# A change to a kernel

A Trainium2 kernel in Tile. Each change is traced through the code before it is run; then its result is given, and at the end why.

## The inputs

From the reference program:

~~~python
kernel_name = 'mk_conv_preact_d4_conv_nchw64_5f0d38'
~~~

The reference program's inputs, by name, type and shape:

~~~text
x: float32 [8, 64, 128, 128]
L0_conv_wh: float32 [18, 64, 1, 15]
L0_conv_bh: float32 [18]
L0_conv_wv: float32 [18, 64, 15, 1]
L0_conv_bv: float32 [18]
L0_conv_wm: float32 [9, 64, 3, 3]
L0_conv_bm: float32 [9]
L0_conv_wd: float32 [64, 64, 3, 3]
L0_conv_gamma: float32 [64]
L0_conv_beta: float32 [64]
L1_conv_weight: float32 [64, 64, 3, 3]
L2_conv_ln1_g: float32 [2, 64]
L2_conv_ln1_b: float32 [2, 64]
L2_conv_lam_re: float32 [2, 64]
L2_conv_lam_im: float32 [2, 64]
L2_conv_B_re: float32 [2, 64, 64]
L2_conv_B_im: float32 [2, 64, 64]
L2_conv_C_re: float32 [2, 64, 128]
L2_conv_C_im: float32 [2, 64, 128]
L2_conv_D: float32 [2, 64]
L2_conv_log_step: float32 [2, 64]
L2_conv_ln2_g: float32 [2, 64]
L2_conv_ln2_b: float32 [2, 64]
L2_conv_ff_enc: float32 [2, 64, 64]
L2_conv_ff_dec: float32 [2, 64, 64]
L2_conv_fusion_w: float32 [64, 128]
L2_conv_fusion_b: float32 [64]
L3_conv_wd: float32 [64, 64, 4, 4]
L3_conv_bd: float32 [64]
L3_conv_bnd_g: float32 [64]
L3_conv_bnd_b: float32 [64]
L3_conv_bnd_m: float32 [64]
L3_conv_bnd_v: float32 [64]
L3_conv_w1: float32 [64, 128, 3, 3]
L3_conv_b1: float32 [64]
L3_conv_bn1_g: float32 [64]
L3_conv_bn1_b: float32 [64]
L3_conv_bn1_m: float32 [64]
L3_conv_bn1_v: float32 [64]
L3_conv_wa: float32 [64, 64, 1, 1]
L3_conv_bna_g: float32 [64]
L3_conv_bna_b: float32 [64]
L3_conv_bna_m: float32 [64]
L3_conv_bna_v: float32 [64]
~~~

## The kernel

This version passes the check below. Parts that the changes do not touch are left out, as marked.

~~~python
import math
from contextlib import ExitStack
from itertools import chain
import concourse.bass as bass
import concourse.tile as tile
from concourse import mybir
from concourse._compat import with_exitstack
F32 = mybir.dt.float32
I32 = mybir.dt.int32
AF = mybir.ActivationFunctionType
ALU = mybir.AluOpType
PSUM = bass.MemoryType.PSUM
DRAM = bass.MemoryType.DRAM
P = 128
C = 64
H = 128
HW = H * H
CH = 512
# ... lines 19 to 23 left out
NS = 64
T = 4
NB = 256
NG = HW // (T * NB)
MAT, COS, SIN, ROT, DEC = 0, T * P, T * P + NB + 1, T * P + 2 * NB + 2, T * P + 2 * NB + 2 + P
# ... lines 29 to 33 left out
BIG = 3.0e38
class Net:
    def __init__(self, tc, ctx, ins, out):
        self.tc, self.nc, self.ins = tc, tc.nc, ins
        x = ins["x"]
        self.nb = x.shape[0]
        self.npair = self.nb // 2
        self.x = x.rearrange("b c h w -> (b c) (h w)")
        self.out = out.rearrange("b c h w -> (b c) (h w)")
        self.const = ctx.enter_context(tc.tile_pool(name="const", bufs=1))
        self.dram = ctx.enter_context(tc.tile_pool(name="dram", bufs=1, space=DRAM))
# ... lines 45 to 62 left out
        with self.tc.tile_pool(name="setup", bufs=1) as sp:
            pid = self.iota(sp, "pid", [(0, 1)], mult=1)
            col = self.iota(sp, "col", [(1, P)])
            self.ident = const.tile([P, P], F32, name="ident")
# ... lines 67 to 77 left out
            mean = sp.tile([P, P], F32, name="mean")
# ... lines 79 to 86 left out
        to = ve if len(v.shape) == 2 else ve.rearrange("p (a b c) -> p a b c", b=v.shape[2], c=v.shape[3])
# ... lines 88 to 94 left out
        for _ in range(3):
# ... lines 96 to 116 left out
        mv = pool.tile([P, 2], F32, tag=tag + "_mv", name=tag + "_mv")
# ... lines 118 to 128 left out
    def block_diag(self, pool, name, src, taps, outs):
        t = pool.tile([P, taps, 2, outs], F32, name=name)
        self.nc.gpsimd.memset(t, 0.0)
        for i in range(2):
            self.nc.sync.dma_start(t[i * C : (i + 1) * C, :, i, :], src)
        return t.rearrange("p t i o -> p t (i o)")
    def run(self):
        tc = self.tc
        with tc.tile_pool(name="keep", bufs=1) as self.keep:
            with tc.tile_pool(name="ystat", bufs=1) as sp:
                self.ystat = sp.tile([P, self.npair * NCH, 6], F32, name="ystat")
                self.deform()
                with tc.tile_pool(name="bn0_ps", bufs=1, space=PSUM) as psum:
                    self.setup_deform(psum)
            self.rest()
    def deform(self):
        tc, nc, ins = self.tc, self.nc, self.ins
# ... lines 146 to 149 left out
        at = {t: n for n, t in enumerate(taps)}
        with ExitStack() as ctx:
# ... lines 152 to 155 left out
            bias = cp.tile([54, 1], F32, name="bias")
            tables = [[self.dram.tile([CELL, LINE, PW], F32, name=f"table{s}{i}") for i in range(2)] for s in range(min(2, self.npair))]
            wd = cp.tile([P, 5, C], F32, name="wd")
# ... lines 159 to 183 left out
                    xs = kept[n] if n in kept else xp.tile([P, 2048], F32, tag="xs", name=f"xs{p}_{n}")
# ... lines 185 to 200 left out
                            xf = kept[g // 4] if held else xp.tile([P, 2048], F32, tag="xs", name=f"xt{p}_{g}")
# ... lines 202 to 205 left out
                        tp = ps_t.tile([P, 4, 2, C], F32, tag="tp", name=f"tp{p}_{g}")
# ... lines 207 to 220 left out
            def offsets(p, e):
# ... lines 222 to 227 left out
                off = offp.tile([P, 3, 8, 18], F32, tag="off", name=f"off{p}_{e}")
                for g in (2 * e, 2 * e + 1):
                    po = ps_conv.tile([54, 4, H], F32, tag="po", name=f"po{p}_{g}")
# ... lines 231 to 248 left out
                    tp = ps_t.tile([P, 4, 3, 18], F32, tag="tp", name=f"to{p}_{g}")
# ... lines 250 to 255 left out
            def positions(p, e, off):
                n = 8 * 18
                h0 = 8 * e
                pos = op.tile([P, 2, n], F32, tag="pos", name=f"pos{p}_{e}")
                cell = op.tile([P, 2, n], F32, tag="cell", name=f"cell{p}_{e}")
                up = op.tile([P, 2, n], F32, tag="up", name=f"up{p}_{e}")
# ... lines 262 to 286 left out
                mask = o[:, 2]
# ... lines 288 to 292 left out
                def weights(quarter):
                    at = slice(36 * quarter, 36 * quarter + 36)
# ... lines 295 to 301 left out
            def sample(p, g, table, idx, work):
                yp = ps_y.tile([P, CH], F32, tag="yp", name=f"yp{p}_{g}")
# ... lines 304 to 306 left out
                for m in range(4):
                    wts = ring[:, (2 * (NCH * p + g) + m // 2) % 3].rearrange("p n b a -> p n (b a)")
                    for i in range(2):
# ... lines 310 to 312 left out
                        for k in range(9):
                            at = (g % 2) * 72 + n0 + k
# ... lines 315 to 330 left out
                        sp = ps_s.tile([P, 4, P], F32, tag="sp", name=f"sp{p}_{g}_{i}_{m}")
# ... lines 332 to 340 left out
                for j in range(5):
                    for i in range(2):
                        rows, src = (half[i], tail) if j == 4 else (slice(0, P), st[i][:, j, :])
# ... lines 344 to 351 left out
            with tc.tile_pool(name="a_first", bufs=1) as fp:
                kept = {n: fp.tile([P, 2048], F32, name=f"kept{n}") for n in range(4, 8)}
                run(statistics(0, kept))
                with tc.tile_pool(name="a_setup", bufs=1) as sp:
                    whv = sp.tile([P, 2, 15, 2, 9], F32, name="whv")
                    wmm = sp.tile([P, 9, 9], F32, name="wmm")
                    for i in range(2):
                        rows = slice(i * C, (i + 1) * C)
# ... lines 360 to 362 left out
                    for i in range(2):
                        rows = slice(i * C, (i + 1) * C)
# ... lines 365 to 373 left out
                    for d in range(2):
                        for i in range(2):
                            to = slice(18 * d + 9 * i, 18 * d + 9 * i + 9)
# ... lines 377 to 383 left out
                    for table in (t for pair in tables for t in pair):
# ... lines 385 to 388 left out
                        for r0, r1 in ((1, CELL - 1 - 1), (CELL - 2, CELL - 1)):
                            nc.scalar.dma_start(flat[r0:r1, 0 : 2 * PW], zeros[0 : r1 - r0, :])
                            nc.scalar.dma_start(flat[r0:r1, (LINE - 2) * PW :], zeros[0 : r1 - r0, :])
                wt = wt.rearrange("p t d i k -> p t (d i k)")
                nc.sync.dma_start(wd[:, 0:4, :], ins["wd"][0:512].rearrange("(j p) o -> p j o", p=P))
                for i in range(2):
                    nc.sync.dma_start(wd[half[i], 4, :], ins["wd"][512:576])
                run(fill(0, kept))
            run(offsets(0, 0))
            for p in range(self.npair):
                more = p + 1 < self.npair
# ... lines 400 to 402 left out
                for e in range(NCH // 2):
# ... lines 404 to 406 left out
                    near = offsets(*nxt) if nxt[0] < self.npair else iter(())
                    idx, weights = ready.pop((p, e))
# ... lines 409 to 421 left out
    def rest(self):
        tc, nc = self.tc, self.nc
        with ExitStack() as ctx:
            pool = lambda name, bufs, **kw: ctx.enter_context(tc.tile_pool(name=name, bufs=bufs, **kw))
            self.big = pool("b_big", 1)
            self.small = pool("b_small", 2)
            self.tables = pool("b_tables", 2)
            self.ps = pool("b_ps", 2, space=PSUM)
            self.ps1 = pool("b_ps1", 1, space=PSUM)
            self.back = [[self.dram.tile([P, 2, NB], F32, name=f"back{d}_{g}") for g in range(NG)] for d in range(2)]
            rooms = [self.big.tile([P, ROOM], F32, name=f"room{k}") for k in range(2)]
            image = lambda t: t[:, 0:HW].rearrange("p (h w) -> p h w", h=H)
            aside = iter(())
            with tc.tile_pool(name="b_first", bufs=6) as wp:
                first = self.finish_deform(0, image(rooms[0]), lambda n: wp.tile([P, 1024], F32, tag="y", name=f"yr0_{n}"))
                for _ in first:
                    pass
            for p in range(self.npair):
                now, other = rooms[p % 2], rooms[(p + 1) % 2]
# ... lines 441 to 448 stand in the diff
        nc, ins, keep = self.nc, self.ins, self.keep
        gamma = self.vec(keep, "gamma", ins["gamma"])
        beta = self.vec(keep, "beta", ins["beta"])
        mv = keep.tile([P, 2], F32, name="bn0_mv")
        nc.vector.bn_aggr(mv, self.ystat)
        gm, gv = self.pooled(keep, psum, "small", mv, self.halfmean, "bn0")
        r = self.rsqrt(keep, gv, 1, EPS, "bn0")
        self.bn0_scale = keep.tile([P, 1], F32, name="bn0_scale")
        nc.vector.tensor_mul(self.bn0_scale, r, gamma)
        t = keep.tile([P, 1], F32, name="bn0_t")
        nc.vector.tensor_mul(t, gm, self.bn0_scale)
        self.bn0_bias = keep.tile([P, 1], F32, name="bn0_bias")
        nc.vector.tensor_sub(self.bn0_bias, beta, t)
    def setup(self, psum, ptag):
        self.state_tab = [self.dram.tile([P, NSTATE], F32, name=f"state_tab{d}") for d in range(2)]
        self.out_tab = [self.dram.tile([P, NOUT], F32, name=f"out_tab{d}") for d in range(2)]
        yield from self.setup_scan(psum, ptag)
        yield from self.setup_nearest()
    def finish_deform(self, p, a, room):
        nc = self.nc
        af = a.rearrange("p h w -> p (h w)")
        st = self.small.tile([P, NCH, 6], F32, tag="st", name=f"gn1_st{p}")
        y = None
        for n in range(17):
            if y is not None:
                s = slice((n - 1) * 1024, n * 1024)
                nc.scalar.activation(y, y, AF.Relu, bias=self.bn0_bias, scale=self.bn0_scale)
                (nc.vector, nc.gpsimd)[n % 2].tensor_add(af[:, s], af[:, s], y)
                for m in (2 * n - 2, 2 * n - 1):
                    nc.vector.bn_stats(st[:, m, :], af[:, m * CH : (m + 1) * CH])
            if n < 16:
                s = slice(n * 1024, (n + 1) * 1024)
                y = room(n)
                nc.sync.dma_start(y, self.y[p][:, s])
                nc.sync.dma_start(af[:, s], self.x[p * P : (p + 1) * P, s])
            yield
        self.gn1 = self.groupnorm(self.small, self.ps1, "small", st, "gn1")
    def pieces(self, p, a, wp):
        nc = self.nc
        af = a.rearrange("p h w -> p (h w)")
        st = self.gn1_st = self.small.tile([P, NCH, 6], F32, tag="st", name=f"gn1_st{p}")
        rooms = {}
        def piece(n):
            s = slice(n * 1024, (n + 1) * 1024)
            def load():
                if n == 1:
                    rooms["spare"] = self.tables.tile([P, NSTATE], F32, tag="tabs", name=f"spare{p}")
                if n % 2:
                    rooms[n] = rooms["spare"][:, 0:1024]
                else:
                    rooms[n] = wp.tile([P, 2, 2, NB], F32, tag="inb", name=f"yr{p}_{n}", bufs=1).rearrange("p i h m -> p (i h m)")
                nc.sync.dma_start(rooms[n], self.y[p][:, s])
                nc.sync.dma_start(af[:, s], self.x[p * P : (p + 1) * P, s])
            def relu():
                nc.scalar.activation(rooms[n], rooms[n], AF.Relu, bias=self.bn0_bias, scale=self.bn0_scale)
            def join():
                nc.gpsimd.tensor_add(af[:, s], af[:, s], rooms[n])
# ... lines 506 to 510 left out
    def conv3x3(self, p, a, room, r, nb, aside):
        nc, src = self.nc, self.ins["l1_w"]
        st = self.small.tile([P, NCH, 6], F32, tag="st", name=f"gn2_st{p}")
        two = room.rearrange("p (i n w) -> p i n w", i=2, w=H)
        half = [slice(0, C), slice(C, P)]
        with self.tc.tile_pool(name=f"b_conv{p}", bufs=1) as cp, self.tc.tile_pool(name=f"b_conv2_{p}", bufs=2) as wp:
            w = cp.tile([P, 2, 2, 3, C], F32, name=f"l1_w{p}")
            nc.gpsimd.memset(w, 0.0)
            for e in range(2):
                for n in range(2):
                    for h in range(2):
                        dy = 2 * n - 1 + h - e
# ... lines 523 to 526 left out
            for n in range(16):
                t = wp.tile([P, 2, 4, H], F32, tag="t", name=f"nx{p}_{n}")
                rows = a[:, 8 * n : 8 * n + 8, :].rearrange("p (m e) w -> p e m w", e=2)
# ... lines 530 to 533 left out
            for n in range(0, H // 2, 4):
                for e in range(2):
                    po = self.ps.tile([P, 4, H], F32, tag="b", name=f"c1_{p}_{n}_{e}")
                    calls = []
                    for dx in (0, -1, 1):
                        c0, c1 = max(0, -dx), min(H, H - dx)
# ... lines 540 to 544 left out
                    rows = a[:, 2 * n : 2 * n + 8, :].rearrange("p (m e) w -> p e m w", e=2)[:, e]
# ... lines 546 to 571 left out
    def setup_scan(self, pp, ptag):
        tc, nc, ins, keep = self.tc, self.nc, self.ins, self.keep
        self.dirs = []
        with tc.tile_pool(name="b_scan_setup", bufs=1) as sp:
# ... lines 576 to 653 left out
            for d in range(2):
# ... lines 655 to 666 left out
                while n < NB:
                    c1, s1 = cs[:, n - 1 : n], sn[:, n - 1 : n]
# ... lines 669 to 680 left out
                u_, v_ = (sp.tile([P, 2, C], F32, tag=f"b{k}", name=f"b{k}_{d}") for k in "uv")
# ... lines 682 to 695 left out
                for k in range(T):
# ... lines 697 to 699 left out
                    tp = pp.tile([P, P], F32, tag=ptag, name=f"tp{k}_{d}")
                    nc.tensor.transpose(tp, m, eye)
                    for f, j in ((0, T - 1 - k), (1, k)):
                        half = slice(j % 2 * C, j % 2 * C + C)
# ... lines 704 to 708 left out
                for f in range(2):
                    rows = slice(f * NS, (f + 1) * NS)
                    c1 = sp.tile([P, C], F32, tag="c1", name=f"c1_{d}{f}")
# ... lines 712 to 722 left out
                    for k in range(1, T + 1):
                        t3 = sp.tile([P, C], F32, tag="t3", name=f"t3_{d}{f}{k}")
                        nc.vector.tensor_scalar(t3, c2, qim[:, k, one], None, ALU.mult)
                        at = T - k if f else k - 1
# ... lines 727 to 778 left out
    def scan_layer(self, p, a, b, r, nb):
        tc, nc = self.tc, self.nc
        st = self.small.tile([P, NCH, 6], F32, tag="st", name=f"gn3_st{p}")
        with tc.tile_pool(name=f"b_scan{p}", bufs=2) as wp:
            ways = [Scan(self, wp, p, d, a, b, st) for d in (1, 0)]
            Norm(self, wp, ways[0], r, nb).run()
            more = p + 1 < self.npair
            Turns(self, ways, self.pieces(p + 1, b, wp) if more else None).run()
            if more:
                self.gn1 = self.groupnorm(self.small, self.ps1, "small", self.gn1_st, "gn1")
        r, nb = self.groupnorm(self.small, self.ps1, "small", st, "gn3")
        nc.vector.scalar_tensor_tensor(nb, self.bias, r, nb, ALU.mult, ALU.add)
        norm = self.small.tile([P, 2], F32, tag="norm", name=f"norm{p}")
        nc.vector.tensor_copy(norm[:, 0:1], r)
        nc.vector.tensor_copy(norm[:, 1:2], nb)
        return norm
    S = H // 4
    L = S * S
    BAND = 3 * P
    def batchnorm(self, name, b=None):
        nc, ins, keep = self.nc, self.ins, self.keep
        g, o, m, v = (self.vec(keep, f"{name}_{k}", ins[f"{name}_{k}"]) for k in "gbmv")
        r = self.rsqrt(keep, v, 1, EPS, name)
        scale = keep.tile([P, 1], F32, name=f"{name}_scale")
        nc.vector.tensor_mul(scale, g, r)
        t = keep.tile([P, 1], F32, name=f"{name}_t")
        if b is None:
# ... lines 806 to 808 left out
        off = keep.tile([P, 1], F32, name=f"{name}_off")
        nc.vector.scalar_tensor_tensor(off, t, scale, o, ALU.mult, ALU.add)
        return scale, off
    def setup_nearest(self):
        nc, ins, keep = self.nc, self.ins, self.keep
        self.bnd = self.batchnorm("bnd", "bd")
        self.bn1 = self.batchnorm("bn1", "b1")
        self.bna = self.batchnorm("bna")
        yield
        self.window_tab = self.dram.tile([P, self.BAND], F32, name="window_tab")
        with self.tc.tile_pool(name="b_window", bufs=1) as sp:
            row = self.part_bits(sp, "win_r", ALU.logical_shift_right, 5)
            col = self.part_bits(sp, "win_c", ALU.bitwise_and, self.S - 1)
            w, t = (sp.tile([P, 12, self.S], F32, name=f"win_{n}") for n in "wt")
            for out, pattern, base, mine in ((w, [(1, 12), (0, self.S)], -4, row), (t, [(0, 12), (1, self.S)], 0, col)):
# ... lines 824 to 830 left out
            yield
    def quarter(self, sp, p, src, norm, x1):
        nc, S = self.nc, self.S
        half = [slice(0, C), slice(C, P)]
        with self.tc.tile_pool(name=f"b_down{p}", bufs=1) as wp, self.tc.tile_pool(name=f"b_down2_{p}", bufs=3) as yp:
            wd = wp.tile([P, 2, 4, C], F32, name=f"l3_wd{p}")
            taps = self.ins["l3_wd"].rearrange("c (m e g) o -> c e m g o", m=2, e=2)
            norms = wp.tile([P, 2, 2], F32, name=f"norms{p}")
            for e in range(2):
                for m in range(2):
                    nc.scalar.dma_start(wd[half[e], m], taps[:, e, m])
# ... lines 842 to 897 stand in the diff
                        nc.tensor.transpose(tp[:, k, :], x1f[:, (4 * m + k) * P : (4 * m + k + 1) * P], self.ident)
                    nc.vector.tensor_copy(xt[:, 4 * m : 4 * m + 4, :], tp)
# ... lines 900 to 937 stand in the diff
            att = sp.tile([P, 1], F32, name=f"att{p}")
            nc.scalar.activation(att, pa, AF.Sigmoid, bias=self.bna[1], scale=self.bna[0])
            with tc.tile_pool(name=f"b_up{p}", bufs=2) as wp:
                phases = [(-1, 0.375, 0.625), (-1, 0.125, 0.875), (1, 0.125, 0.875), (1, 0.375, 0.625)]
                wide = wp.tile([P, S, S + 2], F32, name=f"wide{p}", bufs=1)
                nc.vector.tensor_scalar(wide[:, :, 1 : S + 1], feat, att, self.bias, ALU.mult, ALU.add)
# ... lines 944 to 985 stand in the diff
        ninth = wp.tile([P, 8], F32, tag="ninth", name=f"ninth{tag}")
# ... lines 987 to 1005 stand in the diff
    def __init__(self, net, wp, p, d, a, b, st):
        self.net, self.nc, self.wp, self.p, self.d, self.a, self.b, self.st = net, net.nc, wp, p, d, a, b, st
        self.w = net.dirs[d]
        self.tabs = net.tables.tile([P, NSTATE], F32, tag="tabs", name=f"tabs{p}_{d}")
        self.nc.sync.dma_start(self.tabs, net.state_tab[d])
    def blocks(self, t, g):
        if self.d:
            return t[:, :, 8 * g : 8 * g + 8].rearrange("p (m j) w -> p j w m", j=T)
        return t[:, 8 * g : 8 * g + 8, :].rearrange("p h (m j) -> p j h m", j=T)
    def both(self, at):
        return self.tabs[:, at : at + NB].unsqueeze(1).to_broadcast([P, 2, NB])
    def name(self, what, f, g):
        return f"{what}{self.p}_{self.d}{f}_{g}"
    def swap(self, to, src):
        for h in range(2):
            self.nc.scalar.copy(to[h * NS : (h + 1) * NS], src[(1 - h) * NS : (2 - h) * NS])
    def stage(self, f, g, tag):
        return self.wp.tile([P, 2, 2, NB], F32, tag=tag, name=self.name("fx", f, g), bufs=1)
    def half(self, c, f, g, e, tag="fx"):
# ... lines 1025 to 1027 left out
    def normed(self, g, fx, e):
        src = self.blocks(self.b, g)[:, e::2]
        self.nc.scalar.activation(fx[:, e].rearrange("p h (o m) -> p h o m", m=self.INNER), src, AF.Identity, bias=self.w["ln1_b"], scale=self.w["ln1_g"])
    def sent(self, f, g, fx, tag):
        bufs = 1 if tag == "inb" else 3
# ... lines 1033 to 1037 left out
    def driven(self, f, g, fx, tag):
        pv = self.net.ps.tile([P, 2, NB], F32, tag=tag, name=self.name("pv", f, g))
        for h in range(2):
            at = MAT + (2 * f + h) * P
            self.nc.tensor.matmul(pv, lhsT=self.tabs[:, at : at + P], rhs=fx[:, :, h, :], start=h == 0, stop=h == 1)
        return pv
    def turned(self, f, g, src, tag):
        pt = self.net.ps.tile([P, 2, NB], F32, tag=tag, name=self.name("pt", f, g))
        self.swap(pt, src)
        return pt
    def times(self, f, g, src, at, tag):
        bufs = 2 if tag == "u" else 1
        o = self.wp.tile([P, 2, NB], F32, tag=tag, name=self.name(f"u{tag}", f, g), bufs=bufs)
        self.nc.vector.tensor_mul(o, src[:, :, ::-1] if f else src, self.both(at + 1))
        return o
    def handed(self, f, g, last, ptag):
        pn = self.net.ps1.tile([P, 2], F32, tag=ptag, name=self.name("pn", f, g))
        self.nc.tensor.matmul(pn, lhsT=self.tabs[:, ROT : ROT + P], rhs=last[:, :, NB], start=True, stop=True)
        return pn
    def begun(self, f, g, pn, ztag):
        z = self.wp.tile([P, 2, NB + 1], F32, tag=ztag, name=self.name("z", f, g), bufs=1 if ztag == "zbk" else 2)
        if pn is None:
# ... lines 1060 to 1077 left out
        t = self.wp.tile([P, 2, NB], F32, tag=tag, name=self.name("xt", f, g), bufs=1)
# ... lines 1079 to 1086 left out
        for n, (lt, mv) in enumerate(calls):
# ... lines 1088 to 1093 left out
    def mixed(self, g, h, hs, tag):
        nc = self.nc
        pc = [self.net.ps.tile([P, 4, 2, C], F32, tag=tag, name=self.name(f"pc{e}", h, g)) for e in range(2)]
        for m in range(2):
            for i in range(2):
                for e in range(2):
                    rows = slice(e * C, (e + 1) * C)
# ... lines 1101 to 1120 left out
        for _ in range(3):
# ... lines 1122 to 1125 left out
    def scaled(self, h, ms, y):
        scale = y[:, 8 * h : 8 * h + 8].rearrange("p (q e) -> p e q", e=2).unsqueeze(3).to_broadcast([P, 2, 4, C])
        self.nc.gpsimd.tensor_mul(ms, ms, scale)
    def flipped(self, g, h, ms, tag):
        tp = self.net.ps1.tile([P, 2, NB], F32, tag=tag, name=self.name("tp", h, g))
# ... lines 1131 to 1134 left out
    def added(self, g, h, tp):
        at = self.blocks(self.a, g)[:, 2 * h : 2 * h + 2]
        self.nc.vector.tensor_add(at, at, tp.rearrange("p j (o m) -> p j o m", m=self.INNER))
    def kept(self, g):
        s = slice(8 * g, 8 * g + 8)
        self.nc.sync.dma_start(self.net.y[self.p].rearrange("p (h w) -> p h w", w=H)[:, s], self.a[:, s])
# ... lines 1141 to 1150 left out
class Norm:
# ... lines 1152 to 1162 left out
        self.net, self.nc, self.wp, self.way, self.plan = net, nc, wp, way, []
# ... lines 1164 to 1166 left out
        pn = net.ps1.tile([P, 1], F32, tag="small", name=f"cn{way.p}")
# ... lines 1168 to 1170 left out
    def step(self, k):
        net, nc, wp, n = self.net, self.nc, self.wp, NCH // 4 - 1 - k
# ... lines 1173 to 1176 left out
        def put(what, fn, key=None):
            def do():
                x = fn()
                if key:
                    c[key] = x
            self.plan.append((k * self.STEP + self.PLAN[what], len(self.plan), do))
# ... lines 1183 to 1190 left out
        def copied(m):
            src = split(c[f"pc{m}"])
# ... lines 1193 to 1201 left out
            vs = wp.tile([P, CH], F32, tag=("h0", "h1")[k % 2], name=f"{self.name}_vs{n}", bufs=1)
# ... lines 1203 to 1233 left out
        def put(what, fn, key=None):
            def do():
                x = fn()
                if key:
                    c[key] = x
            self.plan.append((n // 2 * self.STEP + self.PLAN[f"{what}_{n % 2}"], len(self.plan), do))
# ... lines 1240 to 1246 left out
        put("uv", lambda: nc.gpsimd.tensor_add(c["u"], c["u"], c["v"]))
# ... lines 1248 to 1262 left out
class Turns:
# ... lines 1264 to 1270 left out
    ALONE = dict(
# ... lines 1272 to 1274 left out
        pc1=17.727, sq1=22.251, var1=27.038, ms1=31.892, tp1=35.793, add1=38.391, root=29.231, store=56.437, stats=67.821, load=-28.051, relu=15.088,
# ... lines 1276 to 1278 left out
    def __init__(self, net, ways, follow):
        self.net, self.ways, self.follow, self.plan = net, ways, follow, []
        self.made = {}
    def at(self, G, what, fn, late=0.0):
        long, short = self.LENGTH
        t = (self.BESIDE, self.ALONE)[G >= NG][what]
        self.plan.append((min(G, NG) * long + max(0, G - NG) * short + t + late, len(self.plan), fn))
    def group(self, w, g):
# ... lines 1287 to 1289 left out
        def put(what, fn, key=None):
            def do():
                r = fn()
                if key:
                    c[key] = r
            self.at(G, what, do)
        put("fx0", lambda: s.half(c, 0, g, 0))
        put("fx1", lambda: s.half(c, 0, g, 1))
# ... lines 1298 to 1303 left out
        put("uv", lambda: nc.gpsimd.tensor_add(c["u"], c["u"], c["v"]))
        if last is not None:
            put("pn", lambda: s.handed(0, g, last["z"], "bs"), "pn")
# ... lines 1307 to 1310 left out
        put("xmb", lambda: s.rotated(1, g, c["zb"]), "x1")
        put("xm", lambda: s.rotated(0, g, c["z"]), "x0")
        put("xtb", lambda: s.crossed(1, g, c["zbt"], "xt"), "xtb")
        put("xt", lambda: s.crossed(0, g, c["zt"], "v"), "xt0")
        put("xsb", lambda: nc.gpsimd.tensor_sub(c["x1"][1], c["x1"][1], c["xtb"]))
        put("xs", lambda: nc.gpsimd.tensor_sub(c["x0"][1], c["x0"][1], c["xt0"]))
        xs = lambda: [(1, c["x1"][0]), (0, c["x0"][0])]
        bits = self.bits[:, 16 + 48 * (G % 4) : 64 + 48 * (G % 4)]
        put("pya", lambda: s.products(g, 0, None, c["in"], xs(), True), "py0")
        put("pyb", lambda: s.products(g, 1, None, None, xs(), True), "py1")
        put("pyc", lambda: s.products(g, 1, c["py1"], c["in"], [], False))
        for h in range(2):
            adds = nc.gpsimd if h and not alone else nc.vector
            put(f"gelu{h}", lambda h=h: s.hidden(g, h, c[f"py{h}"]), f"hs{h}")
            put(f"sum{h}", lambda h=h, adds=adds: adds.tensor_add(c[f"hs{h}"], c[f"hs{h}"], c["in"][:, :, h, :]))
            put(f"pc{h}", lambda h=h: s.mixed(g, h, c[f"hs{h}"], "y" if h and not alone else "x"), f"pc{h}")
            put(f"sq{h}", lambda h=h: s.emptied(g, h, c[f"pc{h}"]), f"sq{h}")
            put(f"var{h}", lambda h=h: s.variance(h, c[f"sq{h}"][0], bits))
            put(f"ms{h}", lambda h=h: s.scaled(h, c[f"sq{h}"][1], c["y"]))
            put(f"tp{h}", lambda h=h: s.flipped(g, h, c[f"sq{h}"][1], "bs"), f"tp{h}")
# ... lines 1331 to 1337 stand in the diff
        c, last = {}, self.made.get(("b", n - 1))
        self.made["b", n] = c
        def put(what, fn, key=None):
            def do():
                r = fn()
                if key:
                    c[key] = r
            self.at(n, what, do)
        put("fxb0", lambda: s.half(c, 1, g, 0))
        put("fxb1", lambda: s.half(c, 1, g, 1))
        put("sendb", lambda: s.sent(1, g, c["fx"], "inb"), "in")
# ... lines 1349 to 1351 left out
        put("vb", lambda: s.times(1, g, c["pt"], SIN, "xt"), "v")
        put("uvb", lambda: nc.gpsimd.tensor_add(c["u"], c["u"], c["v"]))
        if last is not None:
            put("pnb", lambda: s.handed(1, g, last["z"], "bs"), "pn")
# ... lines 1356 to 1358 left out
    def run(self):
        first, second = self.ways
        first.tables()
        first.matrix()
        self.bits = self.net.ps1.tile([P, 2 * NB], F32, tag="small", name=f"bits{first.p}")
        for w, way in enumerate(self.ways):
# ... lines 1365 to 1370 left out
        self.at(NG - 1, "pyc", second.tables, 0.001)
        self.at(NG - 1, "pc1", second.matrix, 0.001)
        if self.follow:
            for n in range(NG):
                for what, fn in zip(("load", "relu", "join", "sums"), self.follow(n)):
                    self.at(NG + n, what, fn)
        with self.net.tc.manual_schedule():
            for _, _, do in sorted(self.plan, key=lambda x: x[:2]):
# ... lines 1379 to 1383 left out
def layouts(i):
    l0, l1, l2, l3 = ({k[len(f"L{n}_conv_") :]: v for k, v in i.items() if k.startswith(f"L{n}_conv_")} for n in range(4))
    d = {"x": i["x"]}
    d["wh"] = l0["wh"][:, :, 0, :].reshape(9, 2, C, 15).transpose(2, 3, 1, 0)
    d["wv"] = l0["wv"][:, :, :, 0].reshape(9, 2, C, 15).transpose(2, 3, 1, 0)
    d["bh"], d["bv"] = l0["bh"].reshape(9, 2).T, l0["bv"].reshape(9, 2).T
    d["wm"], d["bm"] = l0["wm"].transpose(1, 2, 3, 0).reshape(C, 9, 9), l0["bm"]
    d["wd"] = l0["wd"].transpose(2, 3, 1, 0).reshape(9 * C, C)
    d["gamma"], d["beta"] = l0["gamma"], l0["beta"]
    d["l1_w"] = l1["weight"].transpose(1, 2, 3, 0).reshape(C, 9, C)
# ... lines 1394 to 1404 left out
def kernel(**inputs):
# ... lines 1406 to 1410 left out
    ins = {k: nc.dram_tensor(f"in_{k}_dram", v.shape, mybir.dt.from_np(v.dtype), kind="ExternalInput").ap() for k, v in arrays.items()}
# ... lines 1412 to 1416 left out
~~~

## The check

Each version is built for the chip and then run in the instruction-level simulator with its race detector on. The run must end, and the outputs must be finite and agree with the reference within bounds. A version can fail by a data race, a semaphore race, a deadlock, NaN or inf, wrong values, a read of memory that it has not written, or a refusal by the build. The simulator fills memory that was never written with NaN and refuses most reads of bytes that still belong to an earlier tile. Tile gives a tile its slot at its first write; tiles of one tag take their slots in the order in which the code first writes them, while other ready work may be reordered; a deadlock over slots is found when the kernel is built.

## Change 1, to the kernel above

~~~diff
--- before.py
+++ after.py
@@ -441,8 +441,7 @@
                 a, b = image(now), image(other)
                 r, nb = self.conv3x3(p, a, other, *self.gn1, aside)
                 norm = self.scan_layer(p, a, b, r, nb)
-                af = now[:, 0:HW]
-                aside = self.neighbours(p, self.y[p] if p + 1 < self.npair else af, norm)
+                aside = self.neighbours(p, None if p + 1 < self.npair else now[:, 0:HW], norm)
             for _ in aside:
                 pass
     def setup_deform(self, psum):
@@ -842,56 +841,108 @@
                 for i in range(2):
                     nc.scalar.dma_start(norms[half[e], i], norm[half[i]])
             wd = wd.rearrange("p m g o -> p (m g) o")
-            pb = self.ps1.tile([P, 1], F32, tag="small", name=f"pb{p}")
-            for t in range(8):
-                for i in range(2):
-                    nc.tensor.matmul(pb[half[i], :], lhsT=wd[:, t, :], rhs=norms[:, i, 1:2], start=t == 0, stop=t == 7)
-            off = wp.tile([P, 1], F32, name=f"l3_off{p}")
-            nc.vector.scalar_tensor_tensor(off, pb, self.bnd[0], self.bnd[1], ALU.mult, ALU.add)
+            rows = src.rearrange("p (u e w) -> p e u w", e=2, w=H)
+            loaded = []
+            def load(n):
+                y = yp.tile([P, 2, 8, H], F32, tag="y", name=f"yq{p}_{n}")
+                for e in range(2):
+                    for i in range(2):
+                        nc.scalar.dma_start(y[half[e], i], rows[half[i], e, 8 * n : 8 * n + 8, :])
+                loaded.append(y.rearrange("p i (h m) (w g) -> p i h m w g", m=2, g=4))
+            load(0)
+            yield
+            wsum = wp.tile([P, C], F32, name=f"l3_ws{p}")
+            nc.vector.tensor_reduce(wsum, wd.rearrange("p t o -> p o t"), axis=mybir.AxisListType.X, op=ALU.add)
             wr = [wp.tile([P, 8, C], F32, name=f"l3_wr{p}_{i}") for i in range(2)]
             for i in range(2):
                 nc.vector.tensor_scalar(wr[i], wd, norms[:, i, 0:1], None, ALU.mult)
+            pb = self.ps1.tile([P, 1], F32, tag="small", name=f"pb{p}")
+            for i in range(2):
+                nc.tensor.matmul(pb[half[i], :], lhsT=wsum, rhs=norms[:, i, 1:2], start=True, stop=True)
+            off = wp.tile([P, 1], F32, name=f"l3_off{p}")
+            nc.vector.scalar_tensor_tensor(off, pb, self.bnd[0], self.bnd[1], ALU.mult, ALU.add)
+            load(1)
             yield
-            rows = src.rearrange("p (u e w) -> p e u w", e=2, w=H)
-            loaded = []
-            for n in range(-2, 8):
+            for n in range(8):
                 if n + 2 < 8:
-                    y = yp.tile([P, 2, 8, H], F32, tag="y", name=f"yq{p}_{n + 2}")
-                    for e in range(2):
-                        for i in range(2):
-                            nc.scalar.dma_start(y[half[e], i], rows[half[i], e, 8 * n + 16 : 8 * n + 24, :])
-                    loaded.append(y)
-                if n < 0:
-                    continue
-                yv = loaded.pop(0).rearrange("p i (h m) (w g) -> p i h m w g", m=2, g=4)
+                    load(n + 2)
+                yv = loaded.pop(0)
                 pd = self.ps.tile([P, 4, S], F32, tag="x", name=f"pd{p}_{n}")
                 for t in range(8):
                     for i in range(2):
                         nc.tensor.matmul(pd[half[i]], lhsT=wr[i][:, t, :], rhs=yv[:, i, :, t // 4, :, t % 4], start=t == 0, stop=t == 7)
                 nc.scalar.activation(x1[:, n * P : (n + 1) * P], pd.rearrange("p h w -> p (h w)"), AF.Relu, bias=off, scale=self.bnd[0])
                 yield
-    def neighbours(self, p, src, norm):
+    def quarter_here(self, sp, p, af, norm, x1):
+        nc, S, L = self.nc, self.S, self.L
+        half = [slice(0, C), slice(C, P)]
+        with self.tc.tile_pool(name=f"b_down{p}", bufs=1) as wp:
+            wd = wp.tile([P, 16, C], F32, name=f"l3_wd{p}")
+            for i in range(2):
+                nc.scalar.dma_start(wd[half[i]], self.ins["l3_wd"])
+            wsum = wp.tile([P, C], F32, name=f"l3_ws{p}")
+            nc.vector.tensor_reduce(wsum, wd.rearrange("p t o -> p o t"), axis=mybir.AxisListType.X, op=ALU.add)
+            wr = wp.tile([P, 16, C], F32, name=f"l3_wr{p}")
+            for k in range(0, 16, 8):
+                nc.vector.tensor_scalar(wr[:, k : k + 8], wd[:, k : k + 8], norm[:, 0:1], None, ALU.mult)
+            view = af.rearrange("p (h u f w g) -> p h f g u w", h=2, f=4, w=S, g=4)
+            pd = [self.ps.tile([P, L // 2], F32, tag="b", name=f"pd{p}_{i}") for i in range(2)]
+            for t in range(16):
+                for i in range(2):
+                    for h in range(2):
+                        to = pd[i][half[h]].rearrange("p (u w) -> p u w", w=S)
+                        nc.tensor.matmul(to, lhsT=wr[half[i], t], rhs=view[half[i], h, t // 4, t % 4], start=t == 0, stop=t == 15)
+            pb = self.ps1.tile([P, 2], F32, tag="small", name=f"pb{p}")
+            for i in range(2):
+                for h in range(2):
+                    nc.tensor.matmul(pb[half[h], i : i + 1], lhsT=wsum[half[i]], rhs=norm[half[i], 1:2], start=True, stop=True)
+            off = wp.tile([P, 2], F32, name=f"l3_off{p}")
+            nc.vector.tensor_scalar(off, pb, self.bnd[0], self.bnd[1], ALU.mult, ALU.add)
+            for i in range(2):
+                nc.scalar.activation(x1[:, i * L // 2 : (i + 1) * L // 2], pd[i], AF.Relu, bias=off[:, i : i + 1], scale=self.bnd[0])
+            yield
+    def neighbours(self, p, here, norm):
         tc, nc, ins, S, L = self.tc, self.nc, self.ins, self.S, self.L
         half = [slice(0, C), slice(C, P)]
-        kept = self.dram.tile([P, L], F32, name=f"x1_{p}")
         with tc.tile_pool(name=f"b_near{p}", bufs=1) as sp:
-            x1f = sp.tile([P, L], F32, name=f"x1q{p}")
             feat = sp.tile([P, S, S], F32, name=f"feat{p}")
+            x1f = feat.rearrange("p h w -> p (h w)")
             cat = sp.tile([P, 2, L], F32, name=f"cat{p}")
-            yield from self.quarter(sp, p, src, norm, x1f)
-            nc.sync.dma_start(kept, x1f)
-            by_channel = kept.rearrange("(i c) l -> c i l", i=2)
-            nc.sync.dma_start(cat[half[0]], by_channel)
+            w1 = sp.tile([P, 9, C], F32, name=f"l3_w1{p}")
+            wa = self.block_diag(sp, f"wa{p}", ins["wa"].rearrange("a (t b) -> a t b", t=1), 1, C)[:, 0, :]
+            nc.sync.dma_start(w1, ins["l3_w1"])
             nc.gpsimd.memset(cat[half[1]], -0.5)
+            if here is None:
+                yield from self.quarter(sp, p, self.y[p], norm, x1f)
+            else:
+                yield from self.quarter_here(sp, p, here, norm, x1f)
+            place = (lambda i, m: (m, i)) if here is None else (lambda i, m: (4 * i + m % 4, m // 4))
             with tc.tile_pool(name=f"b_far{p}", bufs=2) as wp:
                 self.window = wp.tile([P, self.BAND], F32, name=f"window{p}", bufs=1)
                 nc.sync.dma_start(self.window, self.window_tab)
+                w2 = wp.tile([C, 9, C], F32, name=f"l3_w2{p}", bufs=1)
+                nc.sync.dma_start(w2, ins["l3_w1"][C:P])
+                masks = [wp.tile([P, 3, P], F32, name=f"mask{p}_{k}", bufs=1) for k in range(4)]
                 xs = wp.tile([P, 2, L], F32, name=f"xs{p}", bufs=1)
-                for h in range(2):
-                    nc.sync.dma_start(xs[half[h]], by_channel)
-                nc.scalar.activation(xs[half[1]], xs[half[1]], AF.Square)
                 xt = wp.tile([P, L // P, P], F32, name=f"xt{p}", bufs=1)
                 own = wp.tile([P, L // P, 2], F32, name=f"own{p}", bufs=1)
+                def filled(t, to, k):
+                    if here is None:
+                        return t[half[to], k], x1f[half[k]]
+                    at = slice(k * L // 2, (k + 1) * L // 2)
+                    return t[half[to], :, at], x1f[half[k]].rearrange("p (i l) -> p i l", i=2)
+                for k in range(2):
+                    o, v = filled(xs, 1, k)
+                    nc.scalar.activation(o, v, AF.Square)
+                o, v = filled(cat, 0, 0)
+                nc.vector.tensor_copy(o, v)
+                o, v = filled(xs, 0, 0)
+                nc.gpsimd.tensor_copy(o, v)
+                for t in masks:
+                    nc.gpsimd.memset(t, 0.0)
+                for t in (cat, xs):
+                    o, v = filled(t, 0, 1)
+                    nc.scalar.copy(o, v)
                 for m in range(2):
                     tp = self.ps.tile([P, 4, P], F32, tag="y", name=f"xt{p}_{m}")
                     for k in range(4):
@@ -900,38 +951,24 @@
                     sq = wp.tile([P, 8, C], F32, tag="sq", name=f"sq{p}_{m}", bufs=1)
                     nc.scalar.activation(sq.rearrange("p a c -> p (a c)"), tp.rearrange("p k c -> p (k c)"), AF.Square)
                     nc.vector.tensor_reduce(own[:, 4 * m : 4 * m + 4].rearrange("p k i -> p (k i)"), sq, axis=mybir.AxisListType.X, op=ALU.add)
-                    yield
+                yield
+                total = sp.tile([P, 4], F32, name=f"total{p}")
+                nc.vector.tensor_sub(w1[half[0]], w1[half[0]], w2)
                 late = None
                 for t in range(L // P):
                     for i in range(2):
-                        key = self.farthest(wp, i, t, cat, xs, own, f"{p}_{i}_{t}")
+                        mask = masks[0] if t == 0 else masks[3] if t == L // P - 1 else masks[1 + i]
+                        self.farthest(wp, i, t, cat, xs, own, place, mask, f"{p}_{i}_{t}")
                         if late:
                             self.means(wp, *late)
-                        late = i, t, key, cat, xt, f"{p}_{i}_{t}"
+                        late = i, t, mask, cat, xt, place, f"{p}_{i}_{t}"
                         yield
+                        if i == 0 and t in (3, 5, 7):
+                            self.features(p, t // 2 - 1, cat, w1, feat, total, "x" if here is None else "b")
                 self.means(wp, *late)
-            with tc.tile_pool(name=f"b_up1_{p}", bufs=1) as wp:
-                w1 = wp.tile([P, 9, C], F32, name=f"l3_w1{p}")
-                w2 = wp.tile([C, 9, C], F32, name=f"l3_w2{p}")
-                nc.sync.dma_start(w1, ins["l3_w1"])
-                nc.sync.dma_start(w2, ins["l3_w1"][C:P])
-                nc.vector.tensor_sub(w1[half[0]], w1[half[0]], w2)
-                wa = self.block_diag(sp, f"wa{p}", ins["wa"].rearrange("a (t b) -> a t b", t=1), 1, C)[:, 0, :]
-                total = sp.tile([P, 2], F32, name=f"total{p}")
-                images = cat.rearrange("p i (h w) -> p i h w", w=S)
-                for n in range(2):
-                    pf = self.ps.tile([P, 16, S], F32, tag="x", name=f"pf{p}_{n}")
-                    for k, t in enumerate([4, 0, 1, 2, 6, 7, 8, 3, 5]):
-                        dy, dx = t // 3 - 1, t % 3 - 1
-                        r0, r1 = max(0, -dy - 16 * n), min(16, S - dy - 16 * n)
-                        c0, c1 = max(0, -dx), min(S, S - dx)
-                        for i in range(2):
-                            mv = images[:, i, 16 * n + dy + r0 : 16 * n + dy + r1, c0 + dx : c1 + dx]
-                            nc.tensor.matmul(pf[half[i], r0:r1, c0:c1], lhsT=w1[:, t, :], rhs=mv, start=k == 0, stop=k == 8)
-                    nc.scalar.activation(feat[:, 16 * n : 16 * n + 16, :], pf, AF.Relu, bias=self.bn1[1], scale=self.bn1[0], accum_out=total[:, n : n + 1])
-                    yield
+                self.features(p, 3, cat, w1, feat, total, "x" if here is None else "b")
             mean = sp.tile([P, 1], F32, name=f"mean{p}")
-            nc.vector.tensor_add(mean, total[:, 0:1], total[:, 1:2])
+            nc.vector.tensor_reduce(mean, total, axis=mybir.AxisListType.X, op=ALU.add)
             nc.vector.tensor_scalar_mul(mean, mean, 1.0 / L)
             pa = self.ps1.tile([P, 1], F32, tag="bs", name=f"pa{p}")
             nc.tensor.matmul(pa, lhsT=wa, rhs=mean, start=True, stop=True)
@@ -944,42 +981,62 @@
                 nc.vector.tensor_copy(wide[:, :, 0], wide[:, :, 1])
                 nc.vector.tensor_copy(wide[:, :, S + 1], wide[:, :, S])
                 yield
+                R = self.STRIP
                 for n in range(8):
+                    if n % (R // 4) == 0:
+                        h0 = 4 * n
+                        up = wp.tile([P, R + 2, H], F32, tag="up", name=f"up{p}_{n}")
+                        uv = up.rearrange("p h (w g) -> p h w g", g=4)
+                        r0, r1 = max(0, h0 - 1), min(S, h0 + R + 1)
+                        m0, m1 = r0 - h0 + 1, r1 - h0 + 1
+                        for k, (side, w_side, w_mid) in enumerate(phases):
+                            t = wp.tile([P, R + 2, S], F32, tag="t", name=f"up_t{p}_{n}_{k}")
+                            nc.scalar.mul(t[:, m0:m1], wide[:, r0:r1, 1 + side : S + 1 + side], w_side)
+                            nc.vector.scalar_tensor_tensor(uv[:, m0:m1, :, k], wide[:, r0:r1, 1 : S + 1], w_mid, t[:, m0:m1], ALU.mult, ALU.add)
+                        if h0 == 0:
+                            nc.vector.tensor_copy(up[:, 0, :], up[:, 1, :])
+                        if h0 + R == S:
+                            nc.vector.tensor_copy(up[:, R + 1, :], up[:, R, :])
+                        yield
                     s = slice(n * 2048, (n + 1) * 2048)
-                    x = wp.tile([P, 4, 4, H], F32, tag="x", name=f"up_x{p}_{n}")
-                    xf = x.rearrange("p h f w -> p (h f w)")
-                    nc.sync.dma_start(xf, self.y[p][:, s])
-                    up = wp.tile([P, 6, H], F32, tag="up", name=f"up{p}_{n}")
-                    uv = up.rearrange("p h (w g) -> p h w g", g=4)
-                    r0, r1 = max(0, 4 * n - 1), min(S, 4 * n + 5)
-                    m0, m1 = r0 - 4 * n + 1, r1 - 4 * n + 1
-                    for k, (side, w_side, w_mid) in enumerate(phases):
-                        t = wp.tile([P, 6, S], F32, tag="t", name=f"up_t{p}_{n}_{k}")
-                        nc.scalar.mul(t[:, m0:m1], wide[:, r0:r1, 1 + side : S + 1 + side], w_side)
-                        nc.vector.scalar_tensor_tensor(uv[:, m0:m1, :, k], wide[:, r0:r1, 1 : S + 1], w_mid, t[:, m0:m1], ALU.mult, ALU.add)
-                    if n == 0:
-                        nc.vector.tensor_copy(up[:, 0, :], up[:, 1, :])
-                    if n == 7:
-                        nc.vector.tensor_copy(up[:, 5, :], up[:, 4, :])
-                    yield
+                    if here is None:
+                        x = wp.tile([P, 4, 4, H], F32, tag="x", name=f"up_x{p}_{n}")
+                        nc.sync.dma_start(x.rearrange("p h f w -> p (h f w)"), self.y[p][:, s])
+                    else:
+                        x = here[:, s].rearrange("p (h f w) -> p h f w", f=4, w=H)
+                    at = 4 * n - h0 + 1
                     for k, (side, w_side, w_mid) in enumerate(phases):
                         rows = x[:, :, k, :]
-                        nc.vector.scalar_tensor_tensor(rows, up[:, 1 + side : 5 + side, :], w_side, rows, ALU.mult, ALU.add)
-                        nc.vector.scalar_tensor_tensor(rows, up[:, 1:5, :], w_mid, rows, ALU.mult, ALU.add)
-                    nc.sync.dma_start(self.out[p * P : (p + 1) * P, s], xf)
+                        nc.vector.scalar_tensor_tensor(rows, up[:, at + side : at + 4 + side, :], w_side, rows, ALU.mult, ALU.add)
+                        nc.vector.scalar_tensor_tensor(rows, up[:, at : at + 4, :], w_mid, rows, ALU.mult, ALU.add)
+                    nc.sync.dma_start(self.out[p * P : (p + 1) * P, s], x.rearrange("p h f w -> p (h f w)"))
                     yield
-    def farthest(self, wp, i, t, cat, xs, own, tag):
-        nc = self.nc
-        m0, m1 = max(0, t - 1), min(self.L // P, t + 2)
-        n = (m1 - m0) * P
+    STRIP = 8
+    def features(self, p, n, cat, w1, feat, total, tag):
+        nc, S = self.nc, self.S
+        half = [slice(0, C), slice(C, P)]
+        images = cat.rearrange("p i (h w) -> p i h w", w=S)
+        pf = self.ps.tile([P, 8, S], F32, tag=tag, name=f"pf{p}_{n}")
+        for k, t in enumerate([4, 0, 1, 2, 6, 7, 8, 3, 5]):
+            dy, dx = t // 3 - 1, t % 3 - 1
+            r0, r1 = max(0, -dy - 8 * n), min(8, S - dy - 8 * n)
+            c0, c1 = max(0, -dx), min(S, S - dx)
+            for i in range(2):
+                mv = images[:, i, 8 * n + dy + r0 : 8 * n + dy + r1, c0 + dx : c1 + dx]
+                nc.tensor.matmul(pf[half[i], r0:r1, c0:c1], lhsT=w1[:, t, :], rhs=mv, start=k == 0, stop=k == 8)
+        nc.scalar.activation(feat[:, 8 * n : 8 * n + 8, :], pf, AF.Relu, bias=self.bn1[1], scale=self.bn1[0], accum_out=total[:, n : n + 1])
+    def farthest(self, wp, i, t, cat, xs, own, place, mask, tag):
+        nc, S, L = self.nc, self.S, self.L
+        l0, l1 = max(0, t * P - 3 * S), min(L, (t + 1) * P + 3 * S)
+        n = l1 - l0
         pd = self.ps.tile([P, self.BAND], F32, tag="x", name=f"d{tag}")[:, 0:n]
-        nc.tensor.matmul(pd, lhsT=cat[:, i, t * P : (t + 1) * P], rhs=xs[:, i, m0 * P : m1 * P], start=True, stop=True)
-        new = lambda name: wp.tile([P, self.BAND], F32, tag=name, name=f"{name}{tag}")[:, 0:n]
+        nc.tensor.matmul(pd, lhsT=cat[:, i, t * P : (t + 1) * P], rhs=xs[:, i, l0:l1], start=True, stop=True)
+        new = lambda name: wp.tile([P, P + 6 * S], F32, tag=name, name=f"{name}{tag}")[:, 0:n]
         d2, key, left = new("d2"), new("key"), new("left")
-        nc.vector.tensor_scalar(d2, pd, -2.0, own[:, t, i : i + 1], ALU.mult, ALU.add)
-        first = (m0 - t + 1) * P
-        window = self.window[:, first : first + n]
-        nc.vector.scalar_tensor_tensor(key, d2, 1e-12, window, ALU.max, ALU.add)
+        k, h = place(i, t)
+        nc.scalar.activation(d2, pd, AF.Identity, bias=own[:, k, h : h + 1], scale=-2.0)
+        first = l0 - t * P + P
+        nc.vector.scalar_tensor_tensor(key, d2, 1e-12, self.window[:, first : first + n], ALU.max, ALU.add)
         top = wp.tile([P, 8], F32, tag="top", name=f"top{tag}")
         nc.vector.max(top, key)
         nc.vector.match_replace(left, top, key, -BIG)
@@ -987,19 +1044,20 @@
         nc.vector.max(ninth, left)
         nc.vector.memset(ninth[:, 1:8], -BIG)
         nc.vector.match_replace(key, ninth, left, -BIG)
-        nc.vector.tensor_scalar(key, key, -0.5 * BIG, None, ALU.is_le)
-        return key
-    def means(self, wp, i, t, key, cat, xt, tag):
+        at = l0 - max(0, t - 1) * P
+        nc.vector.tensor_scalar(mask.rearrange("p k w -> p (k w)")[:, at : at + n], key, -0.5 * BIG, None, ALU.is_le)
+    def means(self, wp, i, t, mask, cat, xt, place, tag):
         nc = self.nc
         m0, m1 = max(0, t - 1), min(self.L // P, t + 2)
         tp = self.ps.tile([P, 3, P], F32, tag="y", name=f"st{tag}")
         for k in range(m1 - m0):
-            nc.tensor.transpose(tp[:, k, :], key[:, k * P : (k + 1) * P], self.ident)
+            nc.tensor.transpose(tp[:, k, :], mask[:, k, :], self.ident)
         sel = wp.tile([P, 3, P], F32, tag="sel", name=f"sel{tag}")
         nc.scalar.copy(sel[:, 0 : m1 - m0, :], tp[:, 0 : m1 - m0, :])
         po = self.ps1.tile([P, P], F32, tag="bs", name=f"po{tag}")
         for k in range(m1 - m0):
-            nc.tensor.matmul(po[C:P, :], lhsT=xt[:, m0 + k, i * C : (i + 1) * C], rhs=sel[:, k, :], start=k == 0, stop=k == m1 - m0 - 1)
+            at, h = place(i, m0 + k)
+            nc.tensor.matmul(po[C:P, :], lhsT=xt[:, at, h * C : (h + 1) * C], rhs=sel[:, k, :], start=k == 0, stop=k == m1 - m0 - 1)
         nc.scalar.mul(cat[C:P, i, t * P : (t + 1) * P], po[C:P, :], 1.0 / 9.0)
 class Scan:
     INNER = 32
@@ -1331,7 +1389,8 @@
             put(f"add{h}", lambda h=h: s.added(g, h, c[f"tp{h}"]))
         put("root", lambda: s.root(g, bits), "y")
         if w:
-            put("store", lambda: s.kept(g))
+            if self.follow:
+                put("store", lambda: s.kept(g))
             put("stats", lambda: s.sums(g))
     def behind(self, n):
         s, nc, g = self.ways[1], self.net.nc, NG - 1 - n
~~~

### Trace

1. The hunks, in order:
 - `run` loop: the last pair passes `now[:, 0:HW]`; the others pass None.
 - `quarter`: DMA loads move earlier, `wsum` replaces the eight-tap bias sum, and `pb` keeps tag "small".
 - `quarter_here`: new. It uses PSUM tag "b" twice, `pb` [P,2] in "small", and reads the SBUF image.
 - `neighbours`: `x1f` aliases `feat`. The DRAM bounce is gone, `filled` copies replace it, and four `masks`, `place` and `total` [P,4] are added.
 - Upsampling: strips of 8 rows, in place on `here`.
 - `features`: 8-row pieces, tag "x" or "b".
 - `farthest` and `means`: band of 128+192 columns, result in `mask`.
 - `Turns`: `store` only if `self.follow`.

2. Source of the last pair. `store` is skipped when there is no follower, so `y[p]` is not refreshed for the last pair. Does anything still read it? `quarter(..., self.y[p], ...)` and the `x` DMA both sit under `here is None`. The last pair reads `here`, which is the room `a` that `added` updates. The skipped store has no reader.

3. `quarter`. Loads of n=0 and n=1 come before the loop, and trip n loads n+2, so at most three `y` tiles are live with `bufs=3`. At n=0 `pop(0)` takes tile 0; at n=6 and n=7 nothing is loaded and tiles 6 and 7 are popped. `wsum` sums t over `wd` [P,8,C]. The matmul over K=128 with `norms[:, i, 1:2]` gives the same bias as eight accumulated taps.

4. `quarter_here` layout. The view factors 16384 = 2·16·4·32·4, and tap t = 4f+g matches weight order `(m e g)`. Output [64,16,32] is 512 fp32, one bank. `pd[i][half[h]]` takes rows `half[i]`, so each bank gets one row tile. Then `x1f[half h, 512i + l]` holds image i, half-image h.

5. `pb` there: `pb[half[h], i : i + 1]` with `lhsT=wsum[half[i]]`. Bank "small" receives row tile 0 (i=0), then row tile 64 (i=1), on the same quadrants. The Trainium skill's "PSUM — Partial Sum Buffer" says two row tiles writing one bank × quadrant at once collide, and that software must order them. Nothing printed orders them beyond the queue. The second `start=True` clears bits only, so column 0 keeps its data. This is a possible bank conflict of one-column writes; whether the detector reports it is not shown. It stays open as a risk.

6. `filled` and `place`. For `here`, k is the half-image: `t[half[to], :, 512k:512k+512]` receives `x1f[half[k]]` viewed as (i l), shape [64,2,512] on both sides. For None, `t[half[to], k]` receives image k. Transposed block b has i = b//4, position block 4h + b%4, and `place(i,m) = (4i + m%4, m//4)` selects it; i=1, m=6 gives (6,1), which is correct. `own` [:, k, h] uses the same index. `cat[half[1]]` holds -0.5 from the memset; `xs` half 1 holds squares. All of `cat` and `xs` is written before `farthest` reads it.

7. Does aliasing `x1f` with `feat` lose data? The first `features` write to `feat` comes at t=3; the last reads of `x1f` are the copies and eight transposes before the t loop. Tile orders this write after those reads.

8. `features` timing. At t=3, i=0 it runs n=0, needing image rows 0..8, blocks 0..2. By then `means` has run through (1,2). At t=5, n=1 needs rows to 16, block 4, done through (1,4). At t=7, n=2 needs row 24, block 6, done through (1,6). n=3 follows the final `means`. The row arithmetic holds: n=0, dy=-1 gives r0=1; n=3, dy=1 gives r1=7. The first tap, 4, covers the whole piece with start.

9. Band arithmetic. For t=0: l0=0, l1=224, at=0. For t=3: l0=288, l1=608, n=320, at=288-256=32, ending at 352 of 384. For t=7: l0=800, n=224, at=32, ending at 256. Unwritten mask columns keep the zeros of `memset`. Each of masks 0, 1, 2 and 3 has a fixed footprint, so the zeros are never disturbed.

10. Does each mask live until its `means`? Formerly `farthest` returned a fresh `key`. Now `mask = masks[0] if t == 0 else masks[3] if t == L // P - 1 else masks[1 + i]`, and `means` lags by one call. By hand:
 - (0,0): `farthest` writes masks[0]; `late` is None, then becomes (0,0,masks[0]).
 - (t=0, i=1): `farthest(1,0)` writes masks[0] again, over the same columns 0..223. Only then does `self.means(wp, *late)` run for i=0, t=0 and transpose masks[0].
 
 So `means` for image 0, block 0 selects by image 1's neighbours.

11. Middle trip: (0,3) writes masks[1], then `means(1,2)` reads masks[2]. (1,3) writes masks[2], then `means(0,3)` reads masks[1]. This is safe. Entering t=1: (0,1) writes masks[1], while `means(1,0)` reads masks[0], which is right.

12. Last trip: (0,7) writes masks[3], then `means(1,6)` reads masks[2]. (1,7) overwrites masks[3], then `means(0,7)` reads it. Image 0, block 7 is wrong as well. Could Tile move `means` ahead of the overwrite? Its dependencies follow the written order, so the read comes after the second write on every schedule. There is no race and no NaN.

13. Reach of the error: positions 0..127 and 896..1023 of image 0 in every pair, a quarter of its 1024 cells, get means over nine positions chosen for another image. These go into `cat[C:P]`, then `pf`, `feat`, the channel mean, `att`, and the output. The two images' keys are unrelated, so the choice differs nearly everywhere.

14. Upsampling. `up` is [P,10,H]. For n=0: r0=0, r1=9, m0=1, m1=10, and row 0 is copied. For n=6: h0=24, r1=32, m1=9, and row 9 is copied from 8. For n=7, `at`=5 and the slice ends at 10. In place on `here`, each 2048-element part is used once. No fault here.

15. PSUM tags stay b, x, y with two slots each plus small and bs: eight banks. The total SBUF cannot be formed from the printed lines.

16. Ranking: the mask reuse at t=0 and t=7 is certain on every schedule and gives finite, wrong values. The two row tiles in `pb` are a possible conflict, not certain. The remaining doubt is whether the output bound is loose enough to hide the wrong selection. The forecast is wrong values.

Verdict before the run: it gives wrong values (chance of passing: 20 in 100).

### Result

The version failed with a data race.

~~~text
PsumBankConflict: PSUM bank conflict (core 0): PE WRITE(pb3_96067) and the earlier PE WRITE(pb3_96067) both use PSUM bank 6, partitions 0-31, and nothing orders them: the earlier instruction is PE instruction #19974 and engine PE is only synchronized with PE instructions through #19909. PSUM collision: two Tensor Engine matmuls from different row tiles (stationary operands at SBUF partitions 0 and 64, tiling mode 64x64) write the same PSUM bank quadrant (partitions 0-63 and 0-63) without ordering. The PE array runs different row tiles of one tiling mode concurrently; on trn2 this is NRT error 1004 (PSUM_COLLISION) at 4 or more fp32 columns per matmul and silently wrong sums at 1-2 columns.
Prior Instruction I-96068 :  PE Matmult out=[dt.float32@pb3_96067_set:[[2, 64], [1, 1]]] in=[dt.float32@norm3_95975_set+1:[[2, 64], [1, 1]], dt.float32@l3_ws3_95996_set:[[64, 64], [1, 64]]] start_tensor_calc=True stop_tensor_calc=True tile_size=(64, 64) tile_position=(0, 0) 
Current Instruction I-96070 :  PE Matmult out=[dt.float32@pb3_96067_set+1:[[2, 64], [1, 1]]] in=[dt.float32@norm3_95975_set+129:[[2, 64], [1, 1]], dt.float32@l3_ws3_95996_set+4096:[[64, 64], [1, 64]]] start_tensor_calc=True stop_tensor_calc=True tile_size=(64, 64) tile_position=(64, 0) 
~~~

## Trying a fix

Step 5 found this collision: `pb3` columns 0 and 1 come from stationary rows 0 and 64, instructions I-96068 and I-96070, in bank 6. Here each row tile of `pb` gets its own PSUM tile. Steps 10 and 12 also found the shared end masks, which need `means` before the overwrite.

~~~diff
--- before.py
+++ after.py
@@ -893,10 +893,10 @@
                         to = pd[i][half[h]].rearrange("p (u w) -> p u w", w=S)
                         nc.tensor.matmul(to, lhsT=wr[half[i], t], rhs=view[half[i], h, t // 4, t % 4], start=t == 0, stop=t == 15)
-            pb = self.ps1.tile([P, 2], F32, tag="small", name=f"pb{p}")
+            off = wp.tile([P, 2], F32, name=f"l3_off{p}")
             for i in range(2):
+                pb = self.ps1.tile([P, 1], F32, tag="small", name=f"pb{p}_{i}")
                 for h in range(2):
-                    nc.tensor.matmul(pb[half[h], i : i + 1], lhsT=wsum[half[i]], rhs=norm[half[i], 1:2], start=True, stop=True)
-            off = wp.tile([P, 2], F32, name=f"l3_off{p}")
-            nc.vector.tensor_scalar(off, pb, self.bnd[0], self.bnd[1], ALU.mult, ALU.add)
+                    nc.tensor.matmul(pb[half[h], :], lhsT=wsum[half[i]], rhs=norm[half[i], 1:2], start=True, stop=True)
+                nc.vector.tensor_scalar(off[:, i : i + 1], pb, self.bnd[0], self.bnd[1], ALU.mult, ALU.add)
             for i in range(2):
                 nc.scalar.activation(x1[:, i * L // 2 : (i + 1) * L // 2], pd[i], AF.Relu, bias=off[:, i : i + 1], scale=self.bnd[0])
@@ -959,4 +959,7 @@
                     for i in range(2):
                         mask = masks[0] if t == 0 else masks[3] if t == L // P - 1 else masks[1 + i]
+                        if late and late[2] is mask:
+                            self.means(wp, *late)
+                            late = None
                         self.farthest(wp, i, t, cat, xs, own, place, mask, f"{p}_{i}_{t}")
                         if late:
~~~

With one slot for tag "small", the matmuls of the second `pb` wait until VectorE has read the first, so rows 0 and 64 never write that bank unordered. Both end masks are transposed before image 1 overwrites them. No SBUF or PSUM tile grows; the extra wait is acyclic. The run stopped before the last pair's output was compared, so a hidden fault in the new layout or the left-out lines remains the main risk. Chance of passing: 84 in 100.

The patched version passed the check.

The pass confirms that the reported collision is gone. The mask hunk was never run alone, so its effect on the output is unproven, though by the code's order it mends the selection. The patched version was not run on a chip. The patch cures both faults. It gives up the lag of `means` behind `farthest` at t=0 and t=7, and the second bias product now waits for VectorE's read of the first. The same slip shows nowhere else in the printed code.

## Why change 1 failed

The deciding rule is in the message and in the Trainium skill's "PSUM — Partial Sum Buffer": different row tiles may not write one bank × quadrant at the same time, and software must order them. Queue order does not, and disjoint columns do not help.

Before the change the bias used `lhsT=wd[:, t, :]` over all 128 partitions, so every matmul into `pb` was of one row tile. A chip would be harmed too: with one column per matmul, the page and the message both give silently wrong sums.

The masks follow another rule: Tile keeps a read after a write that stands before it in the code, so a buffer reused before its delayed reader is written serves the new data. The fresh `key` of each `farthest` call protected these lines before.

The trace in hindsight. Step 5 found the pair, then left it: "whether the detector reports it is not shown. It stays open as a risk." Step 16 called it "a possible conflict, not certain". Yet the check runs with a race detector on, and it objects to missing order, not to timing. The slices `wsum[half[i]]` and `pb[half[h], i : i + 1]`, with no instruction of another engine between them, already settled it.

Steps 10 to 12 read the order correctly. Step 13 gave no estimate of how far that error carries through `pf` and `att`, and nothing printed supports its claim that the choice "differs nearly everywhere". Step 16 named the doubt about the output bound, but still ranked the mask error above the collision. The failing run ended in the race report, and the patched version mends the masks as well, so neither shows whether the wrong selection alone would leave the bounds.

To carry over. When a matmul over all 128 partitions is split into halves of the stationary operand's partitions, check that matmuls from different row tiles do not write one PSUM bank × quadrant with only queue order between them, disjoint columns included. Count that, for two matmuls of one tiling mode, as a certain race report, and rank a small value error below it unless its size at the output has been estimated.
